# A change to a kernel

A Trainium2 kernel in Tile. Each change is traced through the code before it is run; then its result is given, and at the end why.

## The inputs

From the reference program:

~~~python
kernel_name = 'mk_flamingo_gated_d2_seqx_r4_c6ae40'
~~~

The reference program's inputs, by name, type and shape:

~~~text
x: float32 [16, 128, 512]
ctx_512: float32 [16, 128, 128]
g_xattn: float32 [2]
g_ffn: float32 [2]
L0_xattn_Wq: float32 [2048, 512]
L0_xattn_w_kc_q: float32 [16, 128, 384]
L0_xattn_w_kc_kv: float32 [16, 128, 128]
L0_xattn_W_qr: float32 [16, 384, 64]
L0_xattn_W_kr: float32 [16, 128, 64]
L0_xattn_Wo: float32 [512, 2048]
L0_ffn_Wr: float32 [512, 8]
L0_ffn_br: float32 [8]
L0_ffn_W1: float32 [512, 2048]
L0_ffn_b1: float32 [2048]
L0_ffn_W2: float32 [2048, 512]
L0_ffn_b2: float32 [512]
L0_ffn_A1: float32 [8, 16, 512]
L0_ffn_B1: float32 [8, 2048, 16]
L0_ffn_A2: float32 [8, 16, 2048]
L0_ffn_B2: float32 [8, 512, 16]
L1_xattn_Wq: float32 [512, 512]
L1_xattn_Wkv_expand: float32 [1024, 128]
L1_xattn_Wout: float32 [512, 512]
L1_ffn_U: float32 [8, 512, 64]
L1_ffn_V: float32 [8, 64, 512]
L1_ffn_W1: float32 [512, 512]
L1_ffn_b1: float32 [512]
L1_ffn_W2: float32 [512, 8]
L1_ffn_b2: float32 [8]
~~~

## The kernel

This version passes the check below. Parts that the changes do not touch are left out, as marked.

~~~python
from contextlib import ExitStack
import concourse.bass as bass
import concourse.tile as tile
from concourse import mybir
from concourse.bass import ts
from concourse.masks import make_causal_mask, make_identity
from concourse._compat import with_exitstack
F32 = mybir.dt.float32
AF = mybir.ActivationFunctionType
ALU = mybir.AluOpType
AX = mybir.AxisListType
PSUM = bass.MemoryType.PSUM
P = 128
NB = 16
D = 512
ND = D // P
GB = 4
NG = NB // GB
GT = GB * P
H = 16
NPAIR = H // 2
R = 64
QC = 3
FF = 2048
NF = FF // P
# ... lines 26 to 28 left out
HD = 32
K2 = 8
BK = 32
NK = P // BK
AHEAD = 2
R2 = 64
EPS = 1e-5
MASKED = -3.4028234663852886e38
# ... lines 37 to 46 left out
):
    nc = tc.nc
    const = ctx.enter_context(tc.tile_pool(name="const", bufs=1))
    xp = ctx.enter_context(tc.tile_pool(name="xp", bufs=1))
    wp = ctx.enter_context(tc.tile_pool(name="wp", bufs=1))
    lnp = ctx.enter_context(tc.tile_pool(name="lnp", bufs=2))
    ps_mm = ctx.enter_context(tc.tile_pool(name="ps_mm", bufs=4, space=PSUM))
    ps_tr = ctx.enter_context(tc.tile_pool(name="ps_tr", bufs=2, space=PSUM))
    ps_acc = ctx.enter_context(tc.tile_pool(name="ps_acc", bufs=2, space=PSUM))
    def mm_tile(name):
        return ps_mm.tile([P, 512], F32, tag="mm", name=name)
    def tr_tile(name):
        return ps_tr.tile([P, 512], F32, tag="tr", name=name)
    def acc_tile(name):
        return ps_acc.tile([P, 512], F32, tag="acc", name=name)
    flip = [0]
    def evacuate(dst, src):
        flip[0] ^= 1
        if flip[0]:
            nc.vector.tensor_copy(dst, src)
        else:
            nc.scalar.copy(dst, src)
    ident = const.tile([P, P], F32, name="ident")
    make_identity(nc, ident)
    mv1 = const.tile([P, NB, 2], F32, name="mv1")
    rstd1 = const.tile([P, NB], F32, name="rstd1")
    eps_t = const.tile([P, 1], F32, name="eps_t")
# ... lines 74 to 77 left out
    xt = []
# ... lines 79 to 82 left out
    gate_x = [gates[:, i : i + 1] for i in range(2)]
    gate_f = [gates[:, 2 + i : 3 + i] for i in range(2)]
    cos_sb = const.tile([P, P], F32, name="cos_sb")
    sin_sb = const.tile([P, P], F32, name="sin_sb")
    wkr_sb = wp.tile([P, H * R], F32, tag="w4", name="wkr_sb")
    fq = wp.tile([P, ND, H * R], F32, tag="w16", name="fq")
    fo = wp.tile([P, H, D], F32, tag="w32a", name="fo")
# ... lines 90 to 93 left out
    mw2_sb = const.tile([P, ND, K2], F32, name="mw2_sb")
    mb1_sb = const.tile([P, ND], F32, name="mb1_sb")
    mb2_sb = const.tile([P, K2], F32, name="mb2_sb")
    def layernorm_T(layer, g):
        n = f"{layer}_{g}"
        xnT = lnp.tile([P, ND, GT], F32, tag="xnT", name=f"xnT_{n}", bufs=1)
        mv = lnp.tile([P, GB, 2], F32, tag="mv", name=f"mv_{n}")
        for i in range(GB):
            st = lnp.tile([P, 6], F32, tag="st", name=f"st_{n}_{i}")
# ... lines 103 to 108 left out
            xn = lnp.tile([P, D], F32, tag="xn", name=f"xn_{n}_{i}")
# ... lines 110 to 118 left out
    ordered = [False]
    def matmul(*args, **kw):
        ins = nc.tensor.matmul(*args, **kw)
        if ordered[0]:
            tc.keep_in_program_order(ins)
    def transpose(*args):
        ins = nc.tensor.transpose(*args)
        if ordered[0]:
            tc.keep_in_program_order(ins)
    def send(dst, src):
        ins = nc.sync.dma_start(out=dst, in_=src)
        if ordered[0]:
            tc.keep_in_program_order(ins)
    def residual(b, ps, gate):
        nc.vector.scalar_tensor_tensor(xt[b], ps, gate, xt[b], ALU.mult, ALU.add)
    def exp_normalised(small, src, dst, n):
        nmx = small.tile([P, 4], F32, tag="nmx", name=f"nmx_{n}")
        nc.vector.tensor_reduce(
            nmx, src.rearrange("p (i l) -> p i l", l=P), AX.X, ALU.max, negate=True
        )
        den = small.tile([P, 4], F32, tag="den", name=f"den_{n}")
        for i in range(4):
            nc.scalar.activation(
                dst[:, ts(i, P)], src[:, ts(i, P)], AF.Exp,
                bias=nmx[:, i : i + 1], accum_out=den[:, i : i + 1],
            )
        rden = small.tile([P, 4], F32, tag="rden", name=f"rden_{n}")
        nc.vector.reciprocal(rden, den)
        d3 = dst.rearrange("p (i l) -> p i l", l=P)
        nc.gpsimd.tensor_tensor(
            d3, d3, rden.unsqueeze(2).to_broadcast([P, 4, P]), ALU.mult
        )
    with tc.tile_pool(name="a0", bufs=2) as ap, tc.tile_pool(name="a0s", bufs=3) as sp:
        def load_kv(g):
            kv = ap.tile([P, GB, P], F32, tag="kv", name=f"kv_{g}", bufs=1)
# ... lines 154 to 194 left out
        with tc.tile_pool(name="fold", bufs=3, side="right") as fp:
# ... lines 196 to 254 left out
            kvT_0 = ap.tile([P, GT], F32, tag="kvT", name="kvT_0", bufs=1)
# ... lines 256 to 269 left out
        rp = right_pools.enter_context(tc.tile_pool(name="a0r", bufs=2, side="right"))
# ... lines 271 to 285 left out
        for t, src in (
            (wr_sb, f_wr.rearrange("(c p) e -> p c e", p=P)),
            (br_sb, f_br.partition_broadcast(P)),
            (bias1_sb, f_b1.rearrange("(c p) -> p c", p=P)),
            (bias2_sb, f_b2.partition_broadcast(P)),
            (mw2_sb, m_w2.rearrange("(c p) e -> p c e", p=P)),
# ... lines 292 to 298 left out
                st = lnp.tile([P, 6], F32, tag="st", name=f"st_a0_{g}_{i}")
# ... lines 300 to 304 left out
            xnT = lnp.tile([P, ND, GT], F32, tag="xnT", name=f"xnT_a0_{g}", bufs=1)
# ... lines 306 to 308 left out
            xn = lnp.tile([P, D], F32, tag="xn", name=f"xn_a0_{g}_{i}")
# ... lines 310 to 317 left out
        def latents(g):
            tr = acc_tile(f"kvtr_{g}")
            for i in range(GB):
                transpose(tr[:, ts(i, P)], roped[g][:, i, :], ident)
            kvT = ap.tile([P, GT], F32, tag="kvT", name=f"kvT_{g}", bufs=1)
            evacuate(kvT, tr)
            roped[g] = roped[g], kvT
        roped, normal = {0: (kvr_0, kvT_0)}, {}
        k_r, q_r = {0: k_0}, {0: q_0}
        ebs, eTs, cxs = {}, {}, {}
        def score(b):
            g, i = divmod(b, GB)
            scores = [mm_tile(f"s_ps{b}_{t}") for t in range(4)]
            for p in range(NPAIR):
                for j in range(2):
                    rows = slice(j * R, (j + 1) * R)
                    matmul(
                        scores[p // 4 * 2 + j][:, ts(p % 4, P)],
                        q_r[g][p][rows, ts(i, P)], k_r[g][p][rows, ts(i, P)],
                        start=True, stop=True,
                    )
            eb = rp.tile([P, H, P], F32, tag="eb", name=f"eb_{b}")
            eTs[b] = rp.tile([P, H, P], F32, tag="eT", name=f"eT_{b}")
            for t in range(4):
                e = ap.tile([P, 4 * P], F32, tag="e", name=f"e_{b}_{t}", bufs=3)
                exp_normalised(sp, scores[t], e, f"a0_{b}_{t}")
                nc.vector.transpose(
                    eb[:, 4 * t : 4 * t + 4, :], e.rearrange("p (n l) -> p n l", l=P)
                )
            ebs[b] = eb
        def carry(b):
            for q in range(NK):
                for k in range(NK):
                    send(eTs[b][ts(k, BK), :, ts(q, BK)], ebs[b][ts(q, BK), :, ts(k, BK)])
# ... lines 352 to 364 left out
        def project(b):
            y_ps = acc_tile(f"y_ps{b}")
            for t in range(4):
                for n in range(4):
                    h = 8 * (t // 2) + 2 * n + t % 2
                    matmul(
                        y_ps, cxs[b][t][:, ts(n, P)], fo[:, h, :],
                        start=(t == 0 and n == 0), stop=(t == 3 and n == 3),
                    )
            residual(b, y_ps, gate_x[0])
# ... lines 375 to 378 left out
        def load_quarters(u):
            q = op.tile([P, 4, 2, P], F32, tag="wo", name=f"quarters_{u}")
            if u < NF // 2:
                near, far = ts(u, P), ts(u + NF // 2, P)
                for n, (half, cols) in enumerate(((0, near), (1, near), (1, far), (0, far))):
                    rows = slice(half * 2 * P, (half + 1) * 2 * P)
                    send(q[:, n], f_w1[rows, cols].rearrange("(c p) f -> p c f", p=P))
            else:
                for n in range(2):
                    rows = slice((u - NF // 2 + n * NF // 2) * P, (u - NF // 2 + n * NF // 2 + 1) * P)
# ... lines 389 to 430 left out
        ordered[0] = True
        for s in range(AHEAD):
            score(s)
        for p in range(NPAIR):
            fold_outward(p, *outward[p])
            if p + 4 < NPAIR:
                outward.append(load_outward(p + 4))
            if p == 3:
                carry(0)
        for s in range(NB + AHEAD):
            b = s - AHEAD
# ... lines 442 to 444 left out
            if AHEAD <= s < NB:
                score(s)
            if s == NB + AHEAD - 1:
                right_pools.close()
                wf_pool = tc.tile_pool(name="wf", bufs=1, side="right")
                wf = wf_pool.__enter__()
# ... lines 451 to 464 stand in the diff
                for i in range(2):
                    normalise(g, s % GB * 2 - 4 + i)
            if b >= 0:
                project(b)
            if 0 < s < NB:
                carry(s)
            for _ in range(0 if s < AHEAD else 2 if s % GB < 2 else 1):
                combine_next()
            if g < NG:
                if s % GB == 0:
                    kv_next = load_kv(g)
                elif s % GB == 1:
                    roped[g] = rope(g, kv_next)
                    deviations(g)
                elif s % GB == 3:
                    k_r[g], q_r[g] = [], []
# ... lines 481 to 490 stand in the diff
    nc.vector.tensor_tensor(b2_d, b2_sb[:, : D // 2], b2_sb[:, D // 2 :], ALU.subtract)
    downs = []
    def load_down():
        n = len(downs)
        if n == 7 * NG:
            return
        w = ring2[:, n % 3]
        downs.append(w)
        near, far = f_w2[: FF // 2], f_w2[FF // 2 :]
        src = (
            near[:, lo], w2_kept[1], far[:, lo], w2_kept[2], w2_kept[0], far[:, hi],
            w2_kept[3],
        )[n % 7]
        if n % 7 in (0, 2, 5):
            src = src.rearrange("(c p) d -> p c d", p=P)
        send(w, src)
    for _ in range(3):
# ... lines 508 to 510 left out
    def measure(g):
# ... lines 512 to 514 left out
        for i in range(GB):
            st = lnp.tile([P, 6], F32, tag="st", name=f"st_f0_{g}_{i}")
# ... lines 517 to 520 left out
        nc.vector.reciprocal(q.rstd, q.rstd)
        return q
    def standardise(q, part):
        g = q.g
        if part == 0:
            q.xnT = lnp.tile([P, ND, GT], F32, tag="xnT", name=f"xnT_f0_{g}", bufs=1)
        for i in range(2 * part, 2 * part + 2):
            xn = lnp.tile([P, D], F32, tag="xn", name=f"xn_f0_{g}_{i}")
            nc.vector.tensor_scalar(
                xn, xt[g * GB + i], q.mv[:, i, 0:1], q.rstd[:, i : i + 1],
                ALU.subtract, ALU.mult,
            )
            tr = tr_tile(f"xtr_f0_{g}_{i}")
            for c in range(ND):
                transpose(tr[:, ts(c, P)], xn[:, ts(c, P)], ident)
            evacuate(q.xnT[:, :, ts(i, P)], tr.rearrange("p (c t) -> p c t", t=P))
    def moments1(b):
        st = lnp.tile([P, 6], F32, tag="st", name=f"st_a1_{b}")
        nc.vector.bn_stats(st, xt[b])
        nc.vector.bn_aggr(mv1[:, b, :], st)
# ... lines 541 to 555 stand in the diff
        for i in range(GB):
            for c in range(ND):
                matmul(
                    r_ps[:, ts(i, E)], xnT[:, c, ts(i, P)], wr_sb[:, c, :],
                    start=(c == 0), stop=(c == ND - 1),
                )
        def small(name, w=E):
            shape = [P, GB, w] if w > 1 else [P, GB]
            return sp.tile(shape, F32, tag=name, name=f"{name}_{g}")
        def per_token(v):
            return v.unsqueeze(2).to_broadcast([P, GB, E])
        pr = small("pr")
        nc.vector.tensor_tensor(
            pr, r_ps[:, : GB * E].rearrange("p (i e) -> p i e", e=E),
            br_sb.unsqueeze(1).to_broadcast([P, GB, E]), ALU.add,
        )
        top = small("top", 1)
        nc.vector.tensor_reduce(top, pr, AX.X, ALU.max)
        nc.vector.tensor_tensor(pr, pr, per_token(top), ALU.subtract)
        nc.scalar.activation(pr, pr, AF.Exp)
# ... lines 576 to 580 left out
        for k in range(2):
# ... lines 582 to 588 left out
            first = small(f"first{k}", 1)
# ... lines 590 to 595 left out
        q.ratio, q.first, q.both = small("ratio", 1), small("gw0", 1), small("gws", 1)
# ... lines 597 to 599 left out
        nc.vector.tensor_scalar(q.both, q.both, gate_f[0], None, ALU.mult)
        nc.vector.tensor_scalar(q.first, w_k[0], gate_f[0], None, ALU.mult)
        q.sel = sel_k
    def spread(q):
        g = q.g
        q.selT = []
        for what in range(3):
            wide = tp.tile([P, GB * E, ER], F32, tag="t", name=f"wide_{g}_{what}")
            if what < 2:
                src = q.sel[what].rearrange("p i e -> p (i e)")
                nc.gpsimd.tensor_copy(
                    wide, src.unsqueeze(2).to_broadcast([P, GB * E, ER])
                )
            else:
                nc.gpsimd.tensor_copy(
                    wide.rearrange("p (i e) r -> p i (e r)", e=E),
                    q.ratio.unsqueeze(2).to_broadcast([P, GB, P]),
                )
            wide = wide.rearrange("p (i e) r -> p i (e r)", e=E)
# ... lines 619 to 625 stand in the diff
        t_ps = tr_tile(f"t_ps{g}")
        for c in range(ND):
            matmul(
                t_ps, a1_sb[:, c, :], q.xnT[:, c, :], start=(c == 0), stop=(c == ND - 1)
# ... lines 630 to 636 stand in the diff
            q.t1.append(t)
    def quarter_tokens(q):
        g, xnT = q.g, q.xnT
# ... lines 640 to 646 stand in the diff
        nc.gpsimd.tensor_tensor(t_3, b22, b12, ALU.subtract)
        nc.vector.tensor_tensor(t_4, b21, t_2, ALU.subtract)
        q.rhs = [b11, b21, t_4, t_1, t_2, t_3, b22]
    def up_pair(q, m):
        g = q.g
        w = ups.pop((g, m))
        far = m + NF // 2
        bias, bias_f = bias1_sb[:, m : m + 1], bias1_sb[:, far : far + 1]
        ps = [tr_tile(f"hs_ps{g}_{m}_{n}") for n in range(2)]
        ps += [mm_tile(f"ht_ps{g}_{m}_{n}") for n in range(2)]
        def product(bank, cols, n):
            dst = ps[bank][:, cols]
            for c in range(2):
# ... lines 660 to 666 stand in the diff
        base_f = tp.tile([P, GT], F32, tag="t", name=f"base_{g}_{far}")
        p1, u2, u3, u4 = part("p1"), part("u2"), part("u3"), part("u4")
        nc.scalar.copy(p1, product(0, lo, 0))
        biased_sum(base[:, lo], product(1, lo, 1), bias, p1)
        nc.vector.tensor_tensor(u2, product(2, lo, 4), p1, ALU.add)
        nc.vector.tensor_tensor(u3, product(0, hi, 5), u2, ALU.add)
        p5 = product(1, hi, 3)
        nc.vector.tensor_tensor(u4, p5, u2, ALU.add)
        biased_sum(base_f[:, hi], p5, bias_f, u3)
        biased_sum(base[:, hi], product(2, hi, 6), bias, u4)
# ... lines 677 to 679 left out
        elif g + 1 < NG:
            load_up(g + 1, m + 2 - NF // 2)
        return base, base_f
    def adapt_pair(q, m, bases):
        g = q.g
        if m == 0:
            q.near = fp.tile([P, NF // 2, 2, half], F32, tag="near", name=f"near_{g}")
# ... lines 687 to 689 left out
        for j, base in enumerate(bases):
            f = m + j * NF // 2
            second = tp.tile([P, GT], F32, tag="t", name=f"a_{g}_{f}")
            for k, a in ((1, second), (0, base)):
                l_ps = mm_tile(f"l_ps{g}_{f}_{k}")
                matmul(l_ps, b1_sb[:, ts(f, P)], q.t1[k], start=True, stop=True)
                nc.vector.tensor_tensor(a, l_ps, base, ALU.add)
                nc.scalar.activation(a, a, AF.Gelu_apprx_tanh)
            nc.vector.tensor_tensor(second, second, q.ratioT, ALU.mult)
            mix = (q.near, q.far)[j][:, m].rearrange("p h t -> p (h t)")
            nc.gpsimd.tensor_tensor(mix, base, second, ALU.add)
            acts.append((f, (base, second)))
        a11, a21, a22 = q.near[:, m, 0], q.near[:, m, 1], q.far[:, m, 1]
        nc.gpsimd.tensor_tensor(s3[:, m], a11, a21, ALU.subtract)
        nc.gpsimd.tensor_tensor(a21, a21, a22, ALU.add)
        nc.gpsimd.tensor_tensor(q.s2[:, m], a21, a11, ALU.subtract)
        return acts
    def adapt(q, m, acts):
        if m == 0:
            q.t2_ps = [acc_tile(f"t2_ps{q.g}_{k}") for k in range(2)]
        for f, act in acts:
            for k in range(2):
                matmul(
                    q.t2_ps[k], a2_sb[:, f, :], act[k],
                    start=(f == 0), stop=(f == NF - 1),
# ... lines 715 to 729 stand in the diff
             q.far[:, :, 1])[n]
# ... lines 731 to 737 stand in the diff
                matmul(
                    dst, a[:, c, ts(i, P)], w[:, c, :],
                    start=(c == 0), stop=(c == NF // 2 - 1 and extra is None),
                )
            if extra is not None:
                t = 2 * extra[0] + i
                matmul(dst, q.t2[:, ts(t, P)], extra[1], start=False, stop=True)
        if n == 2:
            a12 = q.far[:, :, 0]
            nc.gpsimd.tensor_tensor(a12, a12, q.s2, ALU.subtract)
        targets = (
            ((0, lo), (0, hi), (1, lo), (1, hi)), ((0, hi), (1, lo), (1, hi)), ((0, lo),),
            ((1, lo), (1, hi)), ((0, hi), (1, hi)), ((0, hi),), ((1, lo),),
        )[n]
        for i in range(2):
            for h, cols in targets:
                t = 2 * h + i
                dst = xt[g * GB + t][:, cols]
                nc.vector.scalar_tensor_tensor(
                    dst, y_ps[:, ts(i, half)], q.first[:, t : t + 1], dst,
                    ALU.mult, ALU.add,
                )
        load_down()
    def bias_out(q):
        for i in range(GB):
            b = q.g * GB + i
# ... lines 764 to 775 stand in the diff
            if g == 0 and m == 0:
                spread(q)
            if held is not None:
                adapt(q, m - 1, held)
            held = adapt_pair(q, m, bases)
# ... lines 781 to 804 stand in the diff
            elif n == 3:
                route(nxt)
                quarter_tokens(nxt)
# ... lines 808 to 1100 stand in the diff
        np.float32(10000.0), np.arange(0, P, 2, dtype=np.float32) / np.float32(P)
    )
    freqs = np.arange(P, dtype=np.float32)[:, None] * inv.astype(np.float32)[None, :]
# ... lines 1104 to 1106 left out
def kernel(**inputs):
# ... lines 1108 to 1112 left out
    arrays = {
        "x": a["x"],
        "kvc": a["ctx_512"],
# ... lines 1116 to 1147 left out
    for name, v in arrays.items():
        v = np.ascontiguousarray(v)
        sent[f"in_{name}"] = v
        aps.append(
            nc.dram_tensor(
# ... lines 1153 to 1155 left out
    aps.append(nc.dram_tensor("out_0", (NB, P, D), F32, kind="ExternalOutput").ap())
# ... lines 1157 to 1160 left out
~~~

## The check

Each version is built for the chip and then run in the instruction-level simulator with its race detector on. The run must end, and the outputs must be finite and agree with the reference within bounds. A version can fail by a data race, a semaphore race, a deadlock, NaN or inf, wrong values, a read of memory that it has not written, or a refusal by the build. The simulator fills memory that was never written with NaN and refuses most reads of bytes that still belong to an earlier tile. Tile gives a tile its slot at its first write; tiles of one tag take their slots in the order in which the code first writes them, while other ready work may be reordered; a deadlock over slots is found when the kernel is built.

## Change 1, to the kernel above

~~~diff
--- before.py
+++ after.py
@@ -451,14 +451,12 @@
                 a1_sb = wf.tile([P, ND, E * ER], F32, name="a1_sb")
                 b1_sb = wf.tile([P, FF], F32, name="b1_sb")
                 a2_sb = wf.tile([P, NF, E * ER], F32, name="a2_sb")
-                b2_sb = wf.tile([P, D], F32, name="b2_sb")
                 send(a1_sb, f_a1T.rearrange("(c p) r -> p c r", p=P))
                 ring1 = wp.tile([P, 2, FF], F32, tag="w16", name="ring1")
                 for m in range(2):
                     load_up(0, m)
                 send(b1_sb, f_b1T)
                 send(a2_sb, f_a2T.rearrange("(c p) r -> p c r", p=P))
-                send(b2_sb, f_b2T)
             if g < NG and s % GB == 2:
                 latents(g)
             if g < NG and s % GB >= 2:
@@ -481,10 +479,16 @@
                     keys_and_queries(g, range(NPAIR))
     half = GT // 2
     lo, hi = slice(0, half), slice(half, GT)
-    pool0 = ExitStack()
-    fp = pool0.enter_context(tc.tile_pool(name="f0", bufs=1))
-    tp = pool0.enter_context(tc.tile_pool(name="f0t", bufs=8))
-    sp = pool0.enter_context(tc.tile_pool(name="f0s", bufs=1))
+    fp_pool = tc.tile_pool(name="f0", bufs=1)
+    fp = fp_pool.__enter__()
+    up_pools = ExitStack()
+    fh = up_pools.enter_context(tc.tile_pool(name="f0h", bufs=1, side="right"))
+    tp = up_pools.enter_context(tc.tile_pool(name="f0t", bufs=8, side="right"))
+    sp = fp
+    b2_sb = fp.tile([P, D], F32, name="b2_sb")
+    send(b2_sb, f_b2T)
+    akv_sb = wp.tile([P, 2 * D], F32, tag="w4", name="akv_sb")
+    send(akv_sb, a_wkvT)
     ring2 = wp.tile([P, 4, NF // 2, D // 2], F32, tag="w32a", name="ring2")
     s3 = ring2[:, 3]
     b2_d = fp.tile([P, D // 2], F32, name="b2_d")
@@ -541,15 +545,6 @@
     def deviations1(bs):
         nc.scalar.activation(rstd1[:, bs], mv1[:, bs, 1], AF.Sqrt, bias=eps_t)
         nc.vector.reciprocal(rstd1[:, bs], rstd1[:, bs])
-    def tokens1(b, dst):
-        xn = lnp.tile([P, D], F32, tag="xn", name=f"xn_a1_{b}")
-        nc.vector.tensor_scalar(
-            xn, xt[b], mv1[:, b, 0:1], rstd1[:, b : b + 1], ALU.subtract, ALU.mult
-        )
-        tr = tr_tile(f"xtr_a1_{b}")
-        for c in range(ND):
-            transpose(tr[:, ts(c, P)], xn[:, ts(c, P)], ident)
-        evacuate(dst[:, :, ts(b % GB, P)], tr.rearrange("p (c t) -> p c t", t=P))
     def route(q):
         g, xnT = q.g, q.xnT
         r_ps = mm_tile(f"r_ps{g}")
@@ -619,7 +614,7 @@
             tr = tr_tile(f"seltr_{g}_{what}")
             for i in range(GB):
                 transpose(tr[:, ts(i, P)], wide[:, i, :], ident)
-            t = fp.tile([P, GT], F32, tag=f"selT{what}", name=f"selT_{g}_{what}")
+            t = fh.tile([P, GT], F32, tag=f"selT{what}", name=f"selT_{g}_{what}")
             evacuate(t, tr)
             q.selT.append(t)
         q.ratioT = q.selT[2]
@@ -630,7 +625,7 @@
             )
         q.t1 = []
         for k in range(2):
-            t = fp.tile([P, GT], F32, tag=f"t1_{k}", name=f"t1_{g}_{k}")
+            t = fh.tile([P, GT], F32, tag=f"t1_{k}", name=f"t1_{g}_{k}")
             nc.vector.scalar_tensor_tensor(
                 t, t_ps, LORA_SCALE, q.selT[k], ALU.mult, ALU.mult
             )
@@ -640,7 +635,7 @@
         b11, b12 = xnT[:, :2, lo], xnT[:, :2, hi]
         b21, b22 = xnT[:, 2:, lo], xnT[:, 2:, hi]
         t_1, t_2, t_3, t_4 = [
-            fp.tile([P, 2, half], F32, tag=f"T{n}", name=f"T{n}_{g}") for n in range(4)
+            fh.tile([P, 2, half], F32, tag=f"T{n}", name=f"T{n}_{g}") for n in range(4)
         ]
         nc.vector.tensor_tensor(t_1, b12, b11, ALU.subtract)
         nc.vector.tensor_tensor(t_2, b22, t_1, ALU.subtract)
@@ -660,7 +655,7 @@
                 matmul(dst, w[:, n, c, :], q.rhs[n][:, c, :], start=c == 0, stop=c == 1)
             return dst
         def part(name):
-            return fp.tile([P, half], F32, tag=name, name=f"{name}_{g}_{m}", bufs=2)
+            return fh.tile([P, half], F32, tag=name, name=f"{name}_{g}_{m}", bufs=2)
         def biased_sum(dst, product, bias, other):
             nc.vector.scalar_tensor_tensor(dst, product, bias, other, ALU.add, ALU.add)
         base = tp.tile([P, GT], F32, tag="t", name=f"base_{g}_{m}")
@@ -715,15 +710,13 @@
                 )
     def second_ranks(q):
         g = q.g
-        t2 = []
-        for k in range(2):
-            t = tp.tile([P, GT], F32, tag="t", name=f"t2_{g}_{k}")
+        q.t2 = fp.tile([P, GT], F32, tag="t2", name=f"t2_{g}_0")
+        second = tp.tile([P, GT], F32, tag="t", name=f"t2_{g}_1")
+        for k, t in enumerate((q.t2, second)):
             nc.vector.scalar_tensor_tensor(
                 t, q.t2_ps[k], LORA_SCALE, q.selT[k], ALU.mult, ALU.mult
             )
-            t2.append(t)
-        nc.vector.tensor_tensor(t2[0], t2[0], t2[1], ALU.add)
-        q.t2 = t2[0]
+        nc.vector.tensor_tensor(q.t2, q.t2, second, ALU.add)
     def down(q, n):
         g = q.g
         a = (q.near[:, :, 0], q.s2, q.far[:, :, 0], s3, q.near[:, :, 1], q.far[:, :, 0],
@@ -731,7 +724,7 @@
         w = downs[7 * g + n]
         extra = {2: (0, b2_sb[:, lo]), 3: (1, b2_sb[:, hi]), 5: (0, b2_sb[:, hi]),
                  6: (1, b2_d)}.get(n)
-        y_ps = mm_tile(f"fy_ps{g}_{n}")
+        y_ps = (acc_tile if n else mm_tile)(f"fy_ps{g}_{n}")
         for i in range(2):
             dst = y_ps[:, ts(i, half)]
             for c in range(NF // 2):
@@ -764,12 +757,240 @@
             nc.vector.scalar_tensor_tensor(
                 xt[b], bias2_sb, q.both[:, i : i + 1], xt[b], ALU.mult, ALU.add
             )
+    scale = 1.0 / float(HD) ** 0.5
+    near = [False]
+    def drain(dst, src):
+        if near[0]:
+            nc.vector.tensor_copy(dst, src)
+        else:
+            evacuate(dst, src)
+    def turned(layer, b, xn, dst):
+        tr = tr_tile(f"xtr_{layer}_{b}")
+        for c in range(ND):
+            transpose(tr[:, ts(c, P)], xn[:, ts(c, P)], ident)
+        drain(dst[:, :, ts(b % GB, P)], tr.rearrange("p (c t) -> p c t", t=P))
+    kv, kvT, xa, ks, qs = {}, {}, {}, {}, {}
+    def load_latents(g):
+        kv[g] = le.tile([P, GB, P], F32, tag="kv", name=f"kv1_{g}", bufs=1)
+        send(kv[g], kvc[g * GB : (g + 1) * GB].rearrange("b l d -> l b d"))
+    def latents(g):
+        tr = tr_tile(f"kv1tr_{g}")
+        for i in range(GB):
+            transpose(tr[:, ts(i, P)], kv[g][:, i, :], ident)
+        kvT[g] = le.tile([P, GT], F32, tag="kvT", name=f"kv1T_{g}")
+        drain(kvT[g], tr)
+        if g + 1 < NG:
+            load_latents(g + 1)
+    def keys(g, c):
+        k_ps = tr_tile(f"k1_ps{g}_{c}")
+        matmul(k_ps, akv_sb[:, ts(c, P)], kvT[g], start=True, stop=True)
+        k_c = le.tile([P, GT], F32, tag=f"k{c}", name=f"k1_{g}_{c}", bufs=1)
+        drain(k_c, k_ps)
+        ks.setdefault(g, []).append(k_c)
+    xn1 = {}
+    def normal1(b):
+        xn1[b] = lnp.tile([P, D], F32, tag="xn", name=f"xn_a1_{b}")
+        nc.vector.tensor_scalar(
+            xn1[b], xt[b], mv1[:, b, 0:1], rstd1[:, b : b + 1], ALU.subtract, ALU.mult
+        )
+    def tokens(b):
+        g = b // GB
+        if b % GB == 0:
+            xa[g] = lnp.tile([P, ND, GT], F32, tag="xnT", name=f"xnT_a1_{g}", bufs=1)
+        turned("a1", b, xn1[b], xa[g])
+    def queries(g, c):
+        q_ps = tr_tile(f"q1_ps{g}_{c}")
+        for d in range(ND):
+            matmul(
+                q_ps, aqo_sb[:, d, ts(c, P)], xa[g][:, d, :],
+                start=(d == 0), stop=(d == ND - 1),
+            )
+        q_c = le.tile([P, GT], F32, tag=f"q{c}", name=f"q1_{g}_{c}")
+        drain(q_c, q_ps)
+        qs.setdefault(g, []).append(q_c)
+    vs, eTs, ebs, oTs = {}, {}, {}, {}
+    def score(b):
+        g, i = divmod(b, GB)
+        v_ps = tr_tile(f"v1_ps{b}")
+        matmul(
+            v_ps, kvT[g][:, ts(i, P)], akv_sb[:, D:], start=True, stop=True
+        )
+        vs[b] = le.tile([P, D], F32, tag="v", name=f"v1_{b}", bufs=AHEAD + 1)
+        nc.scalar.copy(vs[b], v_ps)
+        scores = [mm_tile(f"s1_ps{b}_{j}") for j in range(4)]
+        for jp in range(2):
+            for c in range(ND):
+                for j in (2 * jp, 2 * jp + 1):
+                    rows = slice(j * HD, (j + 1) * HD)
+                    matmul(
+                        scores[j][:, ts(c, P)],
+                        qs[g][c][rows, ts(i, P)], ks[g][c][rows, ts(i, P)],
+                        start=True, stop=True,
+                    )
+        ebs[b] = eb
+        for j in range(4):
+            e = le.tile([P, 4 * P], F32, tag="e", name=f"e1_{b}_{j}", bufs=4)
+            nc.vector.scalar_tensor_tensor(
+                e.rearrange("p (c l) -> p c l", l=P),
+                scores[j].rearrange("p (c l) -> p c l", l=P),
+                scale, causal_b, ALU.mult, ALU.add,
+            )
+            exp_normalised(ls, e, e, f"a1_{b}_{j}")
+            nc.vector.transpose(
+                ebs[b][:, 4 * j : 4 * j + 4, :], e.rearrange("p (c l) -> p c l", l=P)
+            )
+    def carry(b):
+        eTs[b] = late[:, 0] if b % 2 else eT_even
+        for q in range(NK):
+            for k in range(q + 1):
+                send(eTs[b][ts(k, BK), :, ts(q, BK)], ebs[b][ts(q, BK), :, ts(k, BK)])
+    def values(b):
+        o_ps = acc_tile(f"o1_ps{b}")
+        for c in range(ND):
+            for j in range(4):
+                h = 4 * c + j
+                matmul(
+                    o_ps[j * HD : (j + 1) * HD, ts(c, P)],
+                    vs[b][:, ts(h, HD)], eTs[b][:, 4 * j + c, :],
+                    start=True, stop=True,
+                )
+        oTs[b] = ap.tile([P, 4 * P], F32, tag="oT", name=f"o1T_{b}")
+        nc.scalar.copy(oTs[b], o_ps)
+    def project(b):
+        y_ps = acc_tile(f"y1_ps{b}")
+        for c in range(ND):
+            matmul(
+                y_ps, oTs[b][:, ts(c, P)], aqo_sb[:, ND + c, :],
+                start=(c == 0), stop=(c == ND - 1),
+            )
+        residual(b, y_ps, gate_x[1])
+        st = lnp.tile([P, 6], F32, tag="st", name=f"st_f1_{b}")
+        nc.vector.bn_stats(st, xt[b])
+        nc.vector.bn_aggr(mvf[:, b, :], st)
+    xf, hs, al, av, avT = {}, {}, {}, {}, {}
+    def ffn_normal(g):
+        bs = slice(g * GB, (g + 1) * GB)
+        nc.scalar.activation(rstdf[:, bs], mvf[:, bs, 1], AF.Sqrt, bias=eps_t)
+        nc.vector.reciprocal(rstdf[:, bs], rstdf[:, bs])
+        for i in range(GB):
+            b = g * GB + i
+            nc.vector.tensor_scalar(
+                late[:, 1, 4 * i : 4 * i + 4].rearrange("p c t -> p (c t)"), xt[b],
+                mvf[:, b, 0:1], rstdf[:, b : b + 1], ALU.subtract, ALU.mult,
+            )
+    def ffn_tokens(g):
+        xf[g] = late[:, 2 + g % 2].rearrange("p (d i) t -> p d (i t)", d=ND)
+        for i in range(GB):
+            turned("f1", g * GB + i, late[:, 1, 4 * i : 4 * i + 4].rearrange(
+                "p c t -> p (c t)"), xf[g])
+    def hidden(g, c):
+        h_ps = tr_tile(f"h1_ps{g}_{c}")
+        for d in range(ND):
+            matmul(
+                h_ps, mw_sb[:, d, ts(c, P)], xf[g][:, d, :],
+                start=(d == 0), stop=(d == ND - 1),
+            )
+        h_c = ap.tile([P, GT], F32, tag=f"h{c}", name=f"h1_{g}_{c}", bufs=1)
+        if near[0]:
+            nc.vector.tensor_scalar(
+                h_c, h_ps, mb1_sb[:, c : c + 1], 0.0, ALU.add, ALU.max
+            )
+        else:
+            nc.scalar.activation(h_c, h_ps, AF.Relu, bias=mb1_sb[:, c : c + 1])
+        hs.setdefault(g, []).append(h_c)
+    def shares(g):
+        l_ps = acc_tile(f"l1_ps{g}")
+        for i in range(GB):
+            for c in range(ND):
+                matmul(
+                    l_ps[:, ts(i, K2)], hs[g][c][:, ts(i, P)], mw2_sb[:, c, :],
+                    start=(c == 0), stop=(c == ND - 1),
+                )
+        a = al[g] = ls.tile([P, GB, K2], F32, tag="al", name=f"al_{g}")
+        nc.vector.tensor_tensor(
+            a, l_ps[:, : GB * K2].rearrange("p (i k) -> p i k", k=K2),
+            mb2_sb.unsqueeze(1).to_broadcast([P, GB, K2]), ALU.add,
+        )
+        red = ls.tile([P, GB], F32, tag="red", name=f"red_{g}")
+        red_b = red.unsqueeze(2).to_broadcast([P, GB, K2])
+        nc.vector.tensor_reduce(red, a, AX.X, ALU.max)
+        nc.vector.tensor_tensor(a, a, red_b, ALU.subtract)
+        nc.scalar.activation(a, a, AF.Exp)
+        nc.vector.tensor_reduce(red, a, AX.X, ALU.add)
+        nc.vector.reciprocal(red, red)
+        nc.vector.tensor_tensor(a, a, red_b, ALU.mult)
+    def ranks(b):
+        g, i = divmod(b, GB)
+        v_ps = tr_tile(f"vx_ps{b}")
+        for d in range(ND):
+            matmul(
+                v_ps, xf[g][:, d, ts(i, P)], mw_sb[:, ND + d, :],
+                start=(d == 0), stop=(d == ND - 1),
+            )
+        av[b] = ap.tile([P, D], F32, tag="av", name=f"av_{b}")
+        nc.vector.tensor_tensor(
+            av[b].rearrange("p (k r) -> p k r", r=R2),
+            v_ps.rearrange("p (k r) -> p k r", r=R2),
+            al[g][:, i, :].unsqueeze(2).to_broadcast([P, K2, R2]), ALU.mult,
+        )
+    def turn_ranks(b):
+        tr = tr_tile(f"avtr_{b}")
+        for c in range(ND):
+            transpose(tr[:, ts(c, P)], av[b][:, ts(c, P)], ident)
+        avT[b] = ap.tile([P, D], F32, tag="avT", name=f"avT_{b}")
+        drain(avT[b], tr)
+    def mixture(b):
+        y_ps = acc_tile(f"my_ps{b}")
+        for c in range(ND):
+            matmul(
+                y_ps, avT[b][:, ts(c, P)], mw_sb[:, 2 * ND + c, :],
+                start=(c == 0), stop=(c == ND - 1),
+            )
+        residual(b, y_ps, gate_f[1])
+        done.append(b)
+    done = []
+    def store(keep):
+        while len(done) > keep:
+            b = done.pop(0)
+            send(out[b], xt[b])
+    def next_queries(g):
+        for c in range(ND):
+            yield 16, lambda c=c: queries(g, c)
+    def mixtures(g):
+        for c in range(ND):
+            yield 16, lambda c=c: hidden(g, c)
+        yield 5, lambda: shares(g)
+        b = g * GB
+        for n in range(GB + 2):
+            if n < GB:
+                yield 16, lambda n=n: ranks(b + n)
+            if 1 <= n <= GB:
+                yield 3, lambda n=n: turn_ranks(b + n - 1)
+            if 2 <= n:
+                yield 16, lambda n=n: mixture(b + n - 2)
+    def at(step, units):
+        return [(step, n, u) for n, u in units]
+    fill = at(AHEAD, next_queries(1)) + at(5.5, next_queries(2))
+    fill += at(6.5, mixtures(0)) + at(9.5, next_queries(3))
+    fill += at(10.5, mixtures(1)) + at(14.5, mixtures(2))
+    owed = [0]
+    normals = {4: (8, 9), 5: (10, 11), 8: (12, 13), 9: (14, 15)}
+    def take(step, cost):
+        owed[0] += cost
+        while owed[0] > 0:
+            if not fill or fill[0][0] > step:
+                owed[0] = 0
+                break
+            _, n, unit = fill.pop(0)
+            unit()
+            owed[0] -= n
     q = measure(0)
     for part in range(2):
         standardise(q, part)
     route(q)
     quarter_tokens(q)
     for g in range(NG):
+        last = g == NG - 1
         held = None
         for m in range(NF // 2):
             bases = up_pair(q, m)
@@ -781,24 +1002,22 @@
             if g > 0 and m == 3:
                 for b in range((g - 1) * GB, g * GB):
                     moments1(b)
-        last = g == NG - 1
         if last:
             deviations1(slice(0, g * GB))
+            aqo_sb = wp.tile([P, 2 * ND, D], F32, tag="w16", name="aqo_sb")
+            for n, w in enumerate((a_wqT, a_woT)):
+                send(aqo_sb[:, n * ND : (n + 1) * ND, :], w.rearrange("(c p) d -> p c d", p=P))
         else:
             nxt = measure(g + 1)
         down(q, 0)
         adapt(q, NF // 2 - 1, held)
         bias_out(q)
         second_ranks(q)
+        if last:
+            break
         for n in range(1, 7):
             down(q, n)
-            if last:
-                if n == 1:
-                    xa_0 = lnp.tile([P, ND, GT], F32, tag="xnT", name="xnT_a1_0", bufs=1)
-                if n <= 2:
-                    for i in range(2):
-                        tokens1(2 * n - 2 + i, xa_0)
-            elif n == 1:
+            if n == 1:
                 standardise(nxt, 0)
             elif n == 2:
                 standardise(nxt, 1)
@@ -808,293 +1027,94 @@
             elif n == 6:
                 spread(nxt)
         q = nxt
-    ordered[0] = False
-    pool0.close()
-    aqo_sb = wp.tile([P, 2 * ND, D], F32, tag="w16", name="aqo_sb")
-    nc.sync.dma_start(out=aqo_sb[:, :ND, :], in_=a_wqT.rearrange("(c p) d -> p c d", p=P))
-    nc.sync.dma_start(out=aqo_sb[:, ND:, :], in_=a_woT.rearrange("(c p) d -> p c d", p=P))
-    akv_sb = wp.tile([P, 2 * D], F32, tag="w4", name="akv_sb")
-    nc.sync.dma_start(out=akv_sb, in_=a_wkvT)
+    up_pools.close()
     wf_pool.__exit__(None, None, None)
-    wm = ctx.enter_context(tc.tile_pool(name="wm", bufs=1, side="right"))
-    mw_sb = wm.tile([P, 3 * ND, D], F32, name="mw_sb")
-    for i, w in enumerate((m_w1, m_vT, m_uT)):
-        nc.sync.dma_start(
-            out=mw_sb[:, i * ND : (i + 1) * ND, :], in_=w.rearrange("(c p) d -> p c d", p=P)
-        )
-    scratch = wp.tile([P, 2 + AHEAD, H, P], F32, tag="w32a", name="scratch")
-    nc.gpsimd.memset(scratch[:, :AHEAD], 0.0)
-    with tc.tile_pool(name="l1", bufs=2) as ap, tc.tile_pool(name="l1s", bufs=3) as sp:
-        scale = 1.0 / float(HD) ** 0.5
-        causal = sp.tile([P, P], F32, name="causal", bufs=1)
-        make_causal_mask(nc, causal, mask_val=MASKED)
-        causal_b = causal.unsqueeze(1).to_broadcast([P, 4, P])
-        near = [False]
-        def drain(dst, src):
-            if near[0]:
-                nc.vector.tensor_copy(dst, src)
-            else:
-                evacuate(dst, src)
-        mvf = sp.tile([P, NB, 2], F32, tag="mvf", name="mvf", bufs=1)
-        rstdf = sp.tile([P, NB], F32, tag="rstdf", name="rstdf", bufs=1)
-        def normal(b):
-            xn = lnp.tile([P, D], F32, tag="xn", name=f"xn_f1_{b}")
-            nc.vector.tensor_scalar(
-                xn, xt[b], mvf[:, b, 0:1], rstdf[:, b : b + 1], ALU.subtract, ALU.mult
-            )
-            return xn
-        def turned(layer, b, xn, dst):
-            tr = tr_tile(f"xtr_{layer}_{b}")
+    le = ctx.enter_context(tc.tile_pool(name="l1e", bufs=2, side="right"))
+    ls = ctx.enter_context(tc.tile_pool(name="l1s", bufs=3, side="right"))
+    causal = ls.tile([P, P], F32, name="causal", bufs=1)
+    make_causal_mask(nc, causal, mask_val=MASKED)
+    causal_b = causal.unsqueeze(1).to_broadcast([P, 4, P])
+    mvf = ls.tile([P, NB, 2], F32, tag="mvf", name="mvf", bufs=1)
+    rstdf = ls.tile([P, NB], F32, tag="rstdf", name="rstdf", bufs=1)
+    eb = le.tile([P, H, P], F32, name="eb1", bufs=1)
+    eT_even = le.tile([P, H, P], F32, name="eT1", bufs=1)
+    nc.gpsimd.memset(eT_even, 0.0)
+    load_latents(0)
+    for n in range(1, 3):
+        for b in (2 * n - 2, 2 * n - 1):
+            normal1(b)
+        down(q, n)
+        for b in (2 * n - 2, 2 * n - 1):
+            tokens(b)
+    for c in range(ND):
+        queries(0, c)
+    latents(0)
+    for c in range(ND):
+        keys(0, c)
+    score(0)
+    for n in range(3, 5):
+        for b in (2 * n - 2, 2 * n - 1):
+            normal1(b)
+        down(q, n)
+        for b in (2 * n - 2, 2 * n - 1):
+            tokens(b)
+    carry(0)
+    score(1)
+    for n in range(5, 7):
+        down(q, n)
+    fp_pool.__exit__(None, None, None)
+    ap = ctx.enter_context(tc.tile_pool(name="l1", bufs=2))
+    mw_sb = ap.tile([P, 3 * ND, D], F32, name="mw_sb", bufs=1)
+    late = wp.tile([P, 4, H, P], F32, tag="w32a", name="late")
+    nc.gpsimd.memset(late[:, 0], 0.0)
+    carry(1)
+    for n, w in enumerate((m_w1, m_vT, m_uT)):
+        send(mw_sb[:, n * ND : (n + 1) * ND, :], w.rearrange("(c p) d -> p c d", p=P))
+    for s in range(AHEAD, NB + AHEAD):
+        b = s - AHEAD
+        first, second, third = (0, 18, 14) if s < GB + AHEAD else (14, 28, 20)
+        values(b)
+        turn = s < NB and s % GB == 0
+        if turn:
+            latents(s // GB)
+        take(s, first)
+        if turn:
             for c in range(ND):
-                transpose(tr[:, ts(c, P)], xn[:, ts(c, P)], ident)
-            drain(dst[:, :, ts(b % GB, P)], tr.rearrange("p (c t) -> p c t", t=P))
-        kv, kvT, xa, ks, qs = {}, {}, {}, {}, {}
-        def load_latents(g):
-            kv[g] = ap.tile([P, GB, P], F32, tag="kv", name=f"kv1_{g}", bufs=1)
-            send(kv[g], kvc[g * GB : (g + 1) * GB].rearrange("b l d -> l b d"))
-        def latents(g):
-            tr = tr_tile(f"kv1tr_{g}")
-            for i in range(GB):
-                transpose(tr[:, ts(i, P)], kv[g][:, i, :], ident)
-            kvT[g] = ap.tile([P, GT], F32, tag="kvT", name=f"kv1T_{g}")
-            drain(kvT[g], tr)
-            if g + 1 < NG:
-                load_latents(g + 1)
-        def keys(g, c):
-            k_ps = tr_tile(f"k1_ps{g}_{c}")
-            matmul(k_ps, akv_sb[:, ts(c, P)], kvT[g], start=True, stop=True)
-            k_c = ap.tile([P, GT], F32, tag=f"k{c}", name=f"k1_{g}_{c}", bufs=1)
-            drain(k_c, k_ps)
-            ks.setdefault(g, []).append(k_c)
-        def tokens(g, i):
-            if i == 0:
-                xa[g] = lnp.tile([P, ND, GT], F32, tag="xnT", name=f"xnT_a1_{g}", bufs=1)
-            tokens1(g * GB + i, xa[g])
-        def queries(g, c):
-            q_ps = tr_tile(f"q1_ps{g}_{c}")
-            for d in range(ND):
-                matmul(
-                    q_ps, aqo_sb[:, d, ts(c, P)], xa[g][:, d, :],
-                    start=(d == 0), stop=(d == ND - 1),
-                )
-            q_c = ap.tile([P, GT], F32, tag=f"q{c}", name=f"q1_{g}_{c}")
-            drain(q_c, q_ps)
-            qs.setdefault(g, []).append(q_c)
-        vs, eTs, ebs, oTs = {}, {}, {}, {}
-        def score(b):
-            g, i = divmod(b, GB)
-            v_ps = tr_tile(f"v1_ps{b}")
-            matmul(
-                v_ps, kvT[g][:, ts(i, P)], akv_sb[:, D:], start=True, stop=True
-            )
-            vs[b] = ap.tile([P, D], F32, tag="v", name=f"v1_{b}", bufs=AHEAD + 1)
-            nc.scalar.copy(vs[b], v_ps)
-            scores = [mm_tile(f"s1_ps{b}_{j}") for j in range(4)]
-            for jp in range(2):
-                for c in range(ND):
-                    for j in (2 * jp, 2 * jp + 1):
-                        rows = slice(j * HD, (j + 1) * HD)
-                        matmul(
-                            scores[j][:, ts(c, P)],
-                            qs[g][c][rows, ts(i, P)], ks[g][c][rows, ts(i, P)],
-                            start=True, stop=True,
-                        )
-            eTs[b] = scratch[:, b % AHEAD]
-            ebs[b] = scratch[:, AHEAD + b % 2]
-            for j in range(4):
-                e = ap.tile([P, 4 * P], F32, tag="e", name=f"e1_{b}_{j}", bufs=4)
-                nc.vector.scalar_tensor_tensor(
-                    e.rearrange("p (c l) -> p c l", l=P),
-                    scores[j].rearrange("p (c l) -> p c l", l=P),
-                    scale, causal_b, ALU.mult, ALU.add,
-                )
-                exp_normalised(sp, e, e, f"a1_{b}_{j}")
-                nc.vector.transpose(
-                    ebs[b][:, 4 * j : 4 * j + 4, :], e.rearrange("p (c l) -> p c l", l=P)
-                )
-        def carry(b):
-            for q in range(NK):
-                for k in range(q + 1):
-                    send(eTs[b][ts(k, BK), :, ts(q, BK)], ebs[b][ts(q, BK), :, ts(k, BK)])
-        def values(b):
-            o_ps = acc_tile(f"o1_ps{b}")
-            for c in range(ND):
-                for j in range(4):
-                    h = 4 * c + j
-                    matmul(
-                        o_ps[j * HD : (j + 1) * HD, ts(c, P)],
-                        vs[b][:, ts(h, HD)], eTs[b][:, 4 * j + c, :],
-                        start=True, stop=True,
-                    )
-            oTs[b] = ap.tile([P, 4 * P], F32, tag="oT", name=f"o1T_{b}")
-            nc.scalar.copy(oTs[b], o_ps)
-        def project(b):
-            y_ps = acc_tile(f"y1_ps{b}")
-            for c in range(ND):
-                matmul(
-                    y_ps, oTs[b][:, ts(c, P)], aqo_sb[:, ND + c, :],
-                    start=(c == 0), stop=(c == ND - 1),
-                )
-            residual(b, y_ps, gate_x[1])
-            st = lnp.tile([P, 6], F32, tag="st", name=f"st_f1_{b}")
-            nc.vector.bn_stats(st, xt[b])
-            nc.vector.bn_aggr(mvf[:, b, :], st)
-        xf, hs, al, av, avT = {}, {}, {}, {}, {}
-        def ffn_tokens(g):
-            xf[g] = ap.tile([P, ND, GT], F32, tag="xf", name=f"xnT_f1_{g}")
-            bs = slice(g * GB, (g + 1) * GB)
-            nc.scalar.activation(rstdf[:, bs], mvf[:, bs, 1], AF.Sqrt, bias=eps_t)
-            nc.vector.reciprocal(rstdf[:, bs], rstdf[:, bs])
-            for b in range(g * GB, (g + 1) * GB):
-                turned("f1", b, normal(b), xf[g])
-        def hidden(g, c):
-            h_ps = tr_tile(f"h1_ps{g}_{c}")
-            for d in range(ND):
-                matmul(
-                    h_ps, mw_sb[:, d, ts(c, P)], xf[g][:, d, :],
-                    start=(d == 0), stop=(d == ND - 1),
-                )
-            h_c = ap.tile([P, GT], F32, tag=f"h{c}", name=f"h1_{g}_{c}", bufs=1)
-            if near[0]:
-                nc.vector.tensor_scalar(
-                    h_c, h_ps, mb1_sb[:, c : c + 1], 0.0, ALU.add, ALU.max
-                )
-            else:
-                nc.scalar.activation(h_c, h_ps, AF.Relu, bias=mb1_sb[:, c : c + 1])
-            hs.setdefault(g, []).append(h_c)
-        def shares(g):
-            l_ps = acc_tile(f"l1_ps{g}")
-            for i in range(GB):
-                for c in range(ND):
-                    matmul(
-                        l_ps[:, ts(i, K2)], hs[g][c][:, ts(i, P)], mw2_sb[:, c, :],
-                        start=(c == 0), stop=(c == ND - 1),
-                    )
-            a = al[g] = sp.tile([P, GB, K2], F32, tag="al", name=f"al_{g}")
-            nc.vector.tensor_tensor(
-                a, l_ps[:, : GB * K2].rearrange("p (i k) -> p i k", k=K2),
-                mb2_sb.unsqueeze(1).to_broadcast([P, GB, K2]), ALU.add,
-            )
-            red = sp.tile([P, GB], F32, tag="red", name=f"red_{g}")
-            red_b = red.unsqueeze(2).to_broadcast([P, GB, K2])
-            nc.vector.tensor_reduce(red, a, AX.X, ALU.max)
-            nc.vector.tensor_tensor(a, a, red_b, ALU.subtract)
-            nc.scalar.activation(a, a, AF.Exp)
-            nc.vector.tensor_reduce(red, a, AX.X, ALU.add)
-            nc.vector.reciprocal(red, red)
-            nc.vector.tensor_tensor(a, a, red_b, ALU.mult)
-        def ranks(b):
-            g, i = divmod(b, GB)
-            v_ps = tr_tile(f"vx_ps{b}")
-            for d in range(ND):
-                matmul(
-                    v_ps, xf[g][:, d, ts(i, P)], mw_sb[:, ND + d, :],
-                    start=(d == 0), stop=(d == ND - 1),
-                )
-            av[b] = ap.tile([P, D], F32, tag="av", name=f"av_{b}")
-            nc.vector.tensor_tensor(
-                av[b].rearrange("p (k r) -> p k r", r=R2),
-                v_ps.rearrange("p (k r) -> p k r", r=R2),
-                al[g][:, i, :].unsqueeze(2).to_broadcast([P, K2, R2]), ALU.mult,
-            )
-        def turn_ranks(b):
-            tr = tr_tile(f"avtr_{b}")
-            for c in range(ND):
-                transpose(tr[:, ts(c, P)], av[b][:, ts(c, P)], ident)
-            avT[b] = ap.tile([P, D], F32, tag="avT", name=f"avT_{b}")
-            drain(avT[b], tr)
-        def mixture(b):
-            y_ps = acc_tile(f"my_ps{b}")
-            for c in range(ND):
-                matmul(
-                    y_ps, avT[b][:, ts(c, P)], mw_sb[:, 2 * ND + c, :],
-                    start=(c == 0), stop=(c == ND - 1),
-                )
-            residual(b, y_ps, gate_f[1])
-            done.append(b)
-        done = []
-        def store(keep):
-            while len(done) > keep:
-                b = done.pop(0)
-                send(out[b], xt[b])
-        def next_queries(g):
-            for i in range(GB):
-                yield 3, lambda i=i: tokens(g, i)
-            for c in range(ND):
-                yield 16, lambda c=c: queries(g, c)
-        def mixtures(g):
-            for c in range(ND):
-                yield 16, lambda c=c: hidden(g, c)
-            yield 5, lambda: shares(g)
-            b = g * GB
-            for n in range(GB + 2):
-                if n < GB:
-                    yield 16, lambda n=n: ranks(b + n)
-                if 1 <= n <= GB:
-                    yield 3, lambda n=n: turn_ranks(b + n - 1)
-                if 2 <= n:
-                    yield 16, lambda n=n: mixture(b + n - 2)
-        def at(step, units):
-            return [(step, n, u) for n, u in units]
-        fill = at(0, next_queries(1)) + at(3.5, next_queries(2))
-        fill += at(6.5, mixtures(0)) + at(8, next_queries(3))
-        fill += at(10.5, mixtures(1)) + at(14.5, mixtures(2))
-        owed = [0]
-        def take(step, cost):
-            owed[0] += cost
-            while owed[0] > 0:
-                if not fill or fill[0][0] > step:
-                    owed[0] = 0
-                    break
-                _, n, unit = fill.pop(0)
-                unit()
-                owed[0] -= n
-        ordered[0] = True
-        load_latents(0)
-        xa[0] = xa_0
-        for c in range(ND):
-            queries(0, c)
-        latents(0)
-        for c in range(ND):
-            keys(0, c)
-        for b in range(NB - GB, NB):
-            moments1(b)
-        deviations1(slice(NB - GB, NB))
-        for s in range(NB + AHEAD):
-            b = s - AHEAD
-            first, second, third = (0, 18, 14) if s < GB + AHEAD else (14, 28, 20)
-            if b >= 0:
-                values(b)
-            turn = 0 < s < NB and s % GB == 0
-            if turn:
-                latents(s // GB)
-            take(s, first)
-            if turn:
-                for c in range(ND):
-                    keys(s // GB, c)
-                owed[0] -= 17
-            if b > 0 and b % GB == 0:
-                ffn_tokens(b // GB - 1)
-                owed[0] -= 12
-            if s < NB:
-                score(s)
-                near[0] = True
-            take(s + 0.5, second)
-            near[0] = False
-            if b >= 0:
-                project(b)
-            take(s + 0.5, third)
-            if s < NB:
-                carry(s)
-            store(2)
-        owed[0] = 0
-        take(NB, 2 * 16)
-        ffn_tokens(NG - 1)
-        take(NB, 1000)
-        for _, unit in mixtures(NG - 1):
-            unit()
-            store(1)
-        store(0)
+                keys(s // GB, c)
+            owed[0] -= 17
+        if s in normals:
+            for b1 in normals[s]:
+                tokens(b1)
+            owed[0] -= 6
+        if b > 0 and b % GB == 0:
+            ffn_tokens(b // GB - 1)
+            owed[0] -= 12
+        if s < NB:
+            score(s)
+            near[0] = True
+        take(s + 0.5, second)
+        near[0] = False
+        project(b)
+        take(s + 0.5, third)
+        if s == AHEAD:
+            for b1 in range(NB - GB, NB):
+                moments1(b1)
+            deviations1(slice(NB - GB, NB))
+        for b1 in normals.get(s + 1, ()):
+            normal1(b1)
+        if b % GB == GB - 1:
+            ffn_normal(b // GB)
+        if s < NB:
+            carry(s)
+        store(2)
+    owed[0] = 0
+    take(NB, 2 * 16)
+    ffn_tokens(NG - 1)
+    take(NB, 1000)
+    for _, unit in mixtures(NG - 1):
+        unit()
+        store(1)
+    store(0)
 def _rope_tables():
     import numpy as np
     inv = np.float32(1.0) / np.power(
~~~

### Trace

1. The hunks, in order.
 - `b2_sb` and its send leave pool `wf`.
 - `pool0` becomes `fp_pool` (left), plus `fh` and `tp` in `up_pools` (right). `sp = fp`. `b2_sb` is now in `fp`; `akv_sb` (tag w4) is sent early.
 - `tokens1` goes. selT, t1, T0..T3 and the parts move to `fh`.
 - `second_ranks`: `q.t2` goes in `fp` tag t2, its partner in `tp`.
 - `down`: bank from `acc_tile` for n ≥ 1.
 - The layer-1 functions move up and use `le`, `ls`, `ap`. One `eb`, `eT_even`, and `late` (tag w32a) replace `scratch`. `normal1` is split from `tokens`, `ffn_normal` from `ffn_tokens`.
 - Last group: `aqo_sb` (tag w16) is sent before `down(q, 0)`, then `break`. Score(0), score(1) and carry(0) are interleaved with downs 1..6.
 - The main loop starts at s=AHEAD=2 with table `normals`.

2. Pool lifetimes. Right side: `wf`, `fh`, `tp`; `up_pools.close()` then `wf_pool.__exit__`, which is last in, first out. Left side: `fp` over lnp, exited before `ap` opens. Does a later `down` read a closed pool? It reads q.near, q.s2, q.far, q.t2, b2_sb, b2_d (fp), `s3` (ring2) and `q.first` (sp, which is fp). selT was last read in `second_ranks`, b1/a2 in `adapt_pair`/`adapt`, the T tiles in `up_pair`; all precede `break`. Moving `b2_sb` to `fp` is what leaves no later reader of `wf` once it is closed.

3. Tags of bufs=1 in `wp`. w4: `akv_sb` follows `wkr_sb`, whose readers belong to the earlier layer. w16: `aqo_sb` follows `ring1`; the last `up_pair` of g=3 is already written, and `load_up(g + 1, ...)` is guarded by `g + 1 < NG`. w32a: `late` is first written by `nc.gpsimd.memset(late[:, 0], 0.0)` after down 6, and `load_down` stops at 7*NG=28. The ordered sync queue therefore never holds a send waiting on a later send.

4. PSUM in `down`. Could acc (2 slots) jam against the two `t2_ps` tiles? `down(q, 0)` uses mm while they live; `second_ranks` reads both before n=1. The next group's `adapt` at m==0 comes after down 6. Each acc bank of `down` is read by its residual additions before a third is needed. The tail's score takes four mm slots, now untouched by downs 1..6. Closed.

5. `eb` and the eT buffers. score(0) writes eb, carry(0) reads it, score(1) writes eb, carry(1) reads it; in the loop score(s) precedes carry(s). eTs: even b gives `eT_even`, odd b `late[:, 0]`. At s=2 values(0) reads eT_even, then carry(2) overwrites it; at s=3 values(1) reads late[:,0], then carry(3). At s=17 values(15) reads late[:,0]. `range(q + 1)` leaves the blocks k>q unwritten, and these are zeros from the two memsets. Tile orders the DMA, the memset and the PE reads.

6. Names. `eb` inside the new `score` is the outer one, assigned before score(0). `ap` still names the closed a0 pool until `ap = ctx.enter_context(...)`; before that `load_latents`, `normal1`, `score`, `keys`, `queries`, `latents`, `tokens` and `carry(0)` run, which use le, ls, lnp, beside the `down` calls, which do not use `ap` either. `near = [False]` is shadowed by the local `near, far` of `load_down`. After `break`, `q` is group 3's object, since `carry`'s q is local.

7. xnT has bufs=1, so xa[g+1] must follow every queries(g) in program order, or the ordered PE would deadlock. xa[0]: tokens 0..3, then queries(0). xa[1]: tokens 4..7. xa[2] first at s=4 (tokens(8)). Is queries(1) finished?
 s=2: take(2,0) nothing; take(2.5,18): 18→2→-14, two units; third 14→0. s=3: 18→2→-14, two more. All four are out before s=4. Closed.

8. xa[2] and xa[3]. s=4: owed -17, -6 gives -23; +18, +14 =9; the head is at step 5.5, so reset to 0. s=5: tokens 10,11, owed -6; +18=12, queries(2,0), -4; +14=10, queries(2,1), -6. s=6: +14=8, third, -8; ffn -20; +28=8, fourth, -8; +20=12, hidden(0,0), -4. tokens(12) at s=8 is thus safe, and score(8) has its queries.
 s=7: hidden 1..3, shares, ranks(0), owed -11. s=8: ranks(1), then -36, +48=12, turn 0, ranks(2), -7. s=9: turn 1, mixture 0, -12, then -18; ranks(3), turn 2, mixture 1, -5. s=10: turn 3, mixture 2, ffn, mixture 3, queries(3,0), -6. s=11: the other three and hidden(1,0). score(12) finds queries(3). tokens 14,15 came at s=9, before them.

9. xf in `late[:, 2 + g % 2]`: is xf[0] overwritten too soon? ffn_tokens(2) is at s=14; ranks of group 0 ended at s=9. For xf[1], ffn_tokens(3) is after the loop. Group 1: s=12 hidden 1..3; s=13 shares, ranks 4,5, turn, ranks 6; s=14 ranks 7. All earlier. `late[:, 1]`: ffn_normal(0) at s=5, ffn_tokens(0) at s=6; ffn_normal(3) at s=17, then read after the loop. No unwritten byte is read.

10. Statistics. b 0..11 have `moments1` at m==3 of g=1..3 and `deviations1(slice(0, g * GB))` with g=3. b 12..15 are done at s==2, after down 6; normal1(12) is at the end of s=7. xn has 2 slots: each pair is turned before the next pair is written.

11. Other slot tags. k bufs=1: keys(1) at s=4 follows score(3). q bufs=2: queries(2) at s=5 needs q_0, last read at score(3); queries(3) needs q_1, last read at score(7). v bufs=3: score(s) follows values(s-2). av/avT bufs=2: ranks(2) follows turn 0, and turn 2 follows mixture 0. No slot waits on a later ordered instruction.

12. Operands. `late[:, 1, 4i:4i+4]` merges to [P,512], and `(d i) t -> d (i t)` is contiguous. `second_ranks` has one PSUM input plus SBUF; gpsimd still touches only SBUF.

13. Space per partition. Visible base: xp 32768 (16 rows of 2048, assumed from D), wp 4096+16384+32768=53248, lnp about 12480, const about 4256: 102752. The Trainium skill gives about 208 KiB usable, 212992; 110240 remains.
 Up phase: fp 16384+16384+8192+2048+2048+1024=46080 plus 1024 allowed for the smalls; fh 6144+4096+8192+8192=26624; tp 16384; wf 18432. Sum 108544.
 Overlap phase: fp 47104; le 2048+4096+8192+16384+6144+8192+8192+8192=61440; ls about 1472. Sum 110016, against 110240.
 Last phase: le+ls 62912, ap 24576+4096+8192+4096+4096=45056. Sum 107968.
 The overlap phase is within a few hundred bytes. The omitted const, far/s2 and routing lines decide it, so the total cannot be closed; the printed sum fits.

14. Weighing. The riskiest reuse is xnT with one slot; it closes with the four queries(1) units issued by s=3. Ordering, slots and values all trace through. The open risk is a refusal for space in the overlap of `fp` with `le`/`ls`, which the printed lines do not show. The forecast is a pass, with H as the alternative.

Verdict before the run: it passes the check (chance of passing: 70 in 100).

### Result

The version passed the check. It also gave the right result on a Trainium2 chip.

## Why change 1 passed

A near version deadlocked:

~~~text
DeadlockException: Deadlock detected!
Tile xnT_a1_2_7048 (needed by I-7054, InstTensorCopy from kernel.py::68) is waiting for a slot of tag 'xnT' of pool 'lnp' (bufs=1); all of that tag's slots are held by xnT_a1_1_6685.
Tile v1_ps3_7061 (needed by I-7062, InstMatmult from kernel.py::121) is waiting for a slot of tag 'tr' of pool 'ps_tr' (bufs=2); all of that tag's slots are held by xtr_a1_8_7049, xtr_a1_9_7055.
Tile xn_a1_12_7615 (needed by I-7616, InstTensorScalarPtr from kernel.py::793) is waiting for a slot of tag 'xn' of pool 'lnp' (bufs=2); all of that tag's slots are held by xn_a1_10_7160, xn_a1_11_7162.
[cut]
~~~

From that version to this one:

~~~diff
--- before.py
+++ after.py
@@ -971,9 +971,9 @@
     def at(step, units):
         return [(step, n, u) for n, u in units]
-    fill = at(AHEAD, next_queries(1)) + at(4.5, next_queries(2))
-    fill += at(6.5, mixtures(0)) + at(8.5, next_queries(3))
+    fill = at(AHEAD, next_queries(1)) + at(5.5, next_queries(2))
+    fill += at(6.5, mixtures(0)) + at(9.5, next_queries(3))
     fill += at(10.5, mixtures(1)) + at(14.5, mixtures(2))
     owed = [0]
-    normals = {3: (8, 9), 4: (10, 11), 7: (12, 13), 8: (14, 15)}
+    normals = {4: (8, 9), 5: (10, 11), 8: (12, 13), 9: (14, 15)}
     def take(step, cost):
         owed[0] += cost
~~~

The easiest place to break is the single `xnT` slot. `tokens(8)` creates `xa[2]`, so all four `queries(1, c)` must stand earlier in the ordered PE stream. Here `normals = {4: (8, 9), ...` keeps that order. At s=2, 18 becomes 2, then -14 (two units), and the 14 brings it to 0. At s=3 the same happens, so all four are out before s=4.

The near version has `normals = {3: (8, 9), ...`. Its `tokens(8)` and `tokens(9)` run at s=3 after `take(3, 0)`, with only two of those units issued; the other two come after `score(3)`: the two tokens take `owed` to -6, so `take(3.5, 18)` issues one (12, then -4) and `take(3.5, 14)` the other (10, then -6).

The message closes the loop. `xnT_a1_2` waits for `xnT_a1_1`, whose remaining readers are those later matmuls. The uncopied turns `xtr_a1_8` and `xtr_a1_9` fill tag `tr`, so `v1_ps3`, the first PE work of `score(3)`, cannot start, and the late queries stand behind it. The wait of `xn_a1_12` is likely downstream.

The deciding rule, slot order of one tag against kept program order, follows from the code and the message. The fill steps 5.5 and 9.5 keep the later groups in step with the shifted tokens.

The trace in hindsight. The forecast was right. Step 7 decided it, and step 8 carried the same count to `xa[2]` and `xa[3]`; recounting `owed` gives the same values through s=14. Step 13's visible sums recount to 110016 against 110240, but its base rests on left-out `const` and `xp` lines and its `fp` sum on left-out `far` and `s2` lines; the pass settles that the space fits. Step 3 relies on left-out readers of the earlier `w4` tile, and the run met no deadlock there. The near version gave no program, so nothing of it reached a chip; this version also gave the right result on one.

To carry over. When a change moves the first write of a one-slot tile within a program-ordered stream, run the work counter by hand and check that every reader of the previous tile is issued before that write, including work queued behind another full tag.
